# A change to a kernel

A Trainium2 kernel in raw Bass. Each change is traced through the code before it is run; then its result is given, and at the end why.

## The inputs

The reference program's inputs, by name, type and shape:

~~~text
x: float32 [6250, 128]
src: int32 [106250]
dst: int32 [106250]
edge_attr_128: float32 [106250, 128]
edge_weight: float32 [106250]
L0_gnn_W: float32 [128, 128]
L0_gnn_b: float32 [128]
L1_gnn_W1: float32 [128, 128]
L1_gnn_b1: float32 [128]
L1_gnn_W2: float32 [128, 128]
L1_gnn_b2: float32 [128]
L2_gnn_W1: float32 [384, 128]
L2_gnn_b1: float32 [128]
L2_gnn_W2: float32 [128, 128]
L2_gnn_b2: float32 [128]
L2_gnn_W3: float32 [128, 128]
L2_gnn_b3: float32 [128]
L2_gnn_Wd1: float32 [128, 512]
L2_gnn_bd1: float32 [512]
L2_gnn_Wd2: float32 [512, 128]
L2_gnn_bd2: float32 [128]
L2_gnn_g1: float32 [128]
L2_gnn_beta1: float32 [128]
L2_gnn_g2: float32 [128]
L2_gnn_beta2: float32 [128]
L3_gnn_W: float32 [256, 128]
~~~

## The kernel

This version passes the check below. Parts that the changes do not touch are left out, as marked.

~~~python
import concourse.bass as bass
from concourse import mybir
from contextlib import ExitStack
P = 128
N_NODES = 6250
N_EDGES = 106250
BLOCKS = -(-N_NODES // P)
NODES = BLOCKS * P
GROUP = 7
GROUPS = BLOCKS // GROUP
SPAN = GROUP * P
HALF = 8
BATCH = 4
ITERATIONS = -(-N_EDGES // (P * HALF * 2))
CHUNKS = ITERATIONS * HALF * 2
EDGES = CHUNKS * P
CHUNKS_AHEAD = CHUNKS + 2 * HALF
STEPS = CHUNKS // BATCH
WIDE = NODES + P
ROW = P + 1
EPS = 1e-5
TABLES = BATCH
ZERO_PARTS = 10
ZERO_COLS = WIDE * ROW // P // ZERO_PARTS
def gnn_program(nc, x, edge_attr_t, first_dst, dst_t, src_t, weight_t, w0_t, w1, w2, e_w1, e_w2, e_w3,
                e_wd1, e_wd2, w_last, row_vectors, e_b1, e_b2, e_bd1, out):
    f32, bf16, i32, u32 = mybir.dt.float32, mybir.dt.bfloat16, mybir.dt.int32, mybir.dt.uint32
    ALU = mybir.AluOpType
    ACT = mybir.ActivationFunctionType
    AX = mybir.AxisListType
    ds = bass.ds
    with ExitStack() as ctx:
        def sb(name, shape, dt=f32):
            return ctx.enter_context(nc.sbuf_tensor(name, shape, dt))
        def sem(name):
            return ctx.enter_context(nc.semaphore(name))
        def dram(name, shape, dt=f32):
            return nc.dram_tensor(name, shape, dt, kind="Internal").ap()
# ... lines 39 to 46 left out
        X = sb("X", [P, BLOCKS, P])
# ... lines 48 to 51 left out
        wt = sb("wt", [P, CHUNKS])
        first = sb("first", [1, CHUNKS], i32)
        rowI = sb("rowI", [P, CHUNKS], i32)
        dstI = rowI
# ... lines 56 to 63 left out
        WL = sb("WL", [P, 2, P])
# ... lines 65 to 79 left out
        count_row = sb("count_row", [1, WIDE])
        count = sb("count", [P, BLOCKS])
        dinv = sb("dinv", [P, BLOCKS])
        cinv = sb("cinv", [P, BLOCKS])
        space = sb("space", [P, 8 * HALF * P])
        def in_space(at, *shape):
            n = shape[0] * shape[1]
            return space[:, at:at + n].rearrange("p (a b) -> p a b", b=shape[1])
# ... lines 88 to 90 left out
        PQ = in_space(0, GROUP, 2 * P)
        HD = in_space(0, 4, SPAN)
        SG = in_space(0, TABLES, GROUP * ROW)
        S1 = acc[:, 0:GROUP * ROW]
        IX = [sb(f"IX{b}", [P, HALF], i32) for b in range(2)]
        rows3 = [sb(f"rows3{b}", [3, HALF * P], bf16) for b in range(2)]
        OT = [sb(f"OT{b}", [P, BATCH, P]) for b in range(2)]
        ET = [sb(f"ET{b}", [P, BATCH, P]) for b in range(2)]
# ... lines 99 to 103 left out
        R = [sb(f"R{b}", [P, BATCH, ROW]) for b in range(2)]
        RX = [sb(f"RX{b}", [P, BATCH], i32) for b in range(2)]
        stage = sb("stage", [P, SPAN])
        firstF = stage[0:1, 0:CHUNKS]
        A = sb("A", [P, GROUP, P])
        V = sb("V", [P, GROUP, P])
        T = sb("T", [P, GROUP, P])
        TX = sb("TX", [P, GROUP, P])
        XT = sb("XT", [P, SPAN])
        HT = V[:].rearrange("p a b -> p (a b)")
        repeats = HT[:, 0:CHUNKS]
        low_bits, high_bits = XT[:, 0:CHUNKS], HT[:, 0:CHUNKS]
        dstF = TX[:].rearrange("p a b -> p (a b)")[:, 0:CHUNKS]
        stats = [sb(f"stats{n}", [P, GROUP, 6]) for n in range(2)]
        mv = [sb(f"mv{n}", [P, GROUP, 2]) for n in range(2)]
        var = [sb(f"var{n}", [P, GROUP]) for n in range(2)]
        root = [sb(f"root{n}", [P, GROUP]) for n in range(2)]
        rstd = [sb(f"rstd{n}", [P, GROUP]) for n in range(2)]
        rstd_dinv = sb("rstd_dinv", [P, GROUP])
        degree = sb("degree", [P, GROUP])
        per_degree = sb("per_degree", [P, GROUP])
        minus_half = sb("minus_half", [P, GROUP])
        B = sb("B", [P, GROUP, P])
        ps = ctx.enter_context(nc.psum_tensor("ps", [P, 8, 512], f32))
        N_LOADS = 17 + 10
        loaded = sem("loaded")
        made_iota = sem("made_iota")
        dve_step = sem("dve_step")
        setup_bc = sem("setup_bc")
        setup_dloc = sem("setup_dloc")
        setup_tr = sem("setup_tr")
        setup_ev = sem("setup_ev")
        rows_out = sem("rows_out")
        zeroed = sem("zeroed")
        gate = {n: sem(f"gate_{n}") for n in ("pool", "act", "dve", "sp")}
        idx_ready = [[sem(f"idx_ready{k}{b}") for b in range(2)] for k in range(4)]
        gathered = [[sem(f"gathered{k}{b}") for b in range(2)] for k in range(4)]
# ... lines 141 to 151 left out
        count_in = sem("count_in")
        deg_made = sem("deg_made")
        root_made = sem("root_made")
        acc_staged = [sem(f"acc_staged{s}") for s in range(4)]
        product = [sem(f"product{s}") for s in range(5)]
        product_read = [sem(f"product_read{s}") for s in range(5)]
        var_ready = [sem(f"var_ready{s}") for s in range(6)]
        root_ready = [sem(f"root_ready{s}") for s in range(6)]
        t_ready = [sem(f"t_ready{s}") for s in range(5)]
        t_stored = [sem(f"t_stored{s}") for s in range(5)]
# ... lines 162 to 199 left out
        def bank(n, k=1):
            return ps[:, n:n + k, :].rearrange("p a b -> p (a b)")
        def blocks_of(ap, width=P, n=GROUP):
            return ap[:, 0:n * width].rearrange("p (a b) -> p a b", b=width)
        def along(ap, n=P):
            return ap.unsqueeze(2).broadcast_to([ap.shape[0], ap.shape[1], n])
        def over(ap, n):
            return ap.unsqueeze(1).broadcast_to([ap.shape[0], n, ap.shape[1]])
        def acc_group(g):
            return acc[:, ds(g * SPAN, SPAN)]
        def x_group(g):
            return X[:, ds(g * GROUP, GROUP), :]
        def window_starts(eng, kind, c, n):
            _, starts = nc.values_load_multi_w_load_instructions(
                first[0:1, ds(c, n)], engines=[kind], min_val=0, max_val=NODES - 1,
                skip_runtime_bounds_check_because="destinations are node numbers")
            return list(starts)
        class Steps:
            def __init__(self, eng):
                self.eng, self.base, self.k, self.i, self.per = eng, 0, 0, None, 0
            def __call__(self, ins):
                self.go(ins)
                self.wait(0)
            def go(self, ins):
                ins.then_inc(dve_step, 1)
                self.k += 1
            def wait(self, back):
                n = self.base + self.k - back
                self.eng.wait_ge(dve_step, n if self.i is None else self.i * self.per + n)
            def enter(self, i, per, start=0):
                self.base += self.k - start * per
                self.i, self.per, self.k = i, per, 0
                self.start = start
            def leave(self, end):
                assert self.k == self.per, (self.k, self.per)
                self.base += end * self.per
                self.i, self.k = None, 0
        @block.sync
        def _(sp):
            SP = mybir.EngineType.SP
            for tile, source in [
                (dstI[:], dst_t), (first[:], first_dst), (srcI[:, 0:CHUNKS], src_t), (wt[:], weight_t),
                (W0[:], w0_t), (W1[:], w1), (W2[:], w2),
                (EW1[:], e_w1.rearrange("(a p) n -> p a n", p=P)), (EW2[:], e_w2), (EW3[:], e_w3),
# ... lines 244 to 267 left out
            def store_groups(s, table, ready):
                rows = table[0:NODES, :].rearrange("(b p) d -> p b d", p=P)
                with sp.Fori(0, GROUPS) as g:
                    sp.wait_ge(ready, g + 1)
                    sp.dma_start(rows[:, ds(g * GROUP, GROUP), :], T[:]).then_inc(t_stored[s], 16)
            store_groups(0, table1, t_ready[0])
            store_groups(1, table2, t_ready[1])
            def load_rows3(b, c, done):
                sp.dma_start(rows3[b][:], edge_rows3[:, ds(c, HALF), :].rearrange("r c e -> r (c e)")
                             ).then_inc(done, 16)
# ... lines 278 to 292 left out
            def load_edges(i, b):
                c = i * 2 * HALF + b * HALF
                if not (type(i) is int and i == 0):
                    sp.wait_ge(h1_product, i * 4 + (2 * b - 2))
                sp.sem_inc(gate["sp"], 1)
                sp.dma_start(Gw[b].rearrange("p a b -> p (a b)"), edge_attr_t[:, ds(c * P, HALF * P)]
                             ).then_inc(e_loaded[b], 16)
                load_rows3(b, c, e_loaded[b])
                for j, n0 in enumerate(window_starts(sp, SP, c, HALF)):
                    sp.dma_start(Win[b][:, j, :], table_q[ds(n0, P), :]).then_inc(q_loaded[b], 16)
# ... lines 303 to 309 left out
            def load_last(i, b):
                c = i * 2 * HALF + b * HALF
                if not (type(i) is int and i == 0):
                    sp.wait_ge(l_bc, i * 4 + (2 * b - 2))
                load_rows3(b, c, l_rows[b])
                if not (type(i) is int and i == 0):
                    sp.wait_ge(m_product, i * 4 + (2 * b - 2))
                sp.sem_inc(gate["sp"], 1)
                for j, n0 in enumerate(window_starts(sp, SP, c, HALF)):
                    sp.dma_start(Win[b][:, j, :], table_x[ds(n0, P), :]).then_inc(l_win[b], 16)
# ... lines 320 to 326 left out
            def load_sums(g):
                sp.wait_ge(sums_used, g)
                for t in range(TABLES):
                    rows = sums_d[t][0:NODES, :].rearrange("(b p) d -> p b d", p=P)
                    sp.dma_start(SG[:, t, :].rearrange("p (a b) -> p a b", b=ROW),
                                 rows[:, ds(g * GROUP, GROUP), :]).then_inc(sums_in, 16)
# ... lines 333 to 335 left out
            sp.wait_ge(out_stored, 16 * GROUPS)
        @block.gpsimd
        def _(pool):
            nc.gpsimd.iota(iotaI, pattern=[[1, P]], base=0, channel_multiplier=0).then_inc(made_iota, 1)
            nc.gpsimd.iota(iopI[:], pattern=[[0, 1]], base=0, channel_multiplier=1).then_inc(made_iota, 1)
            nc.gpsimd.memset(zeros[:], 0.0).then_inc(made_iota, 1)
            nc.gpsimd.memset(acc[:], 0.0).then_inc(made_iota, 1)
            nc.gpsimd.memset(count_row[:], 0.0).then_inc(made_iota, 1)
            nc.gpsimd.memset(minus_half[:], -0.5).then_inc(made_iota, 1)
            nc.gpsimd.memset(srcI[:, CHUNKS:CHUNKS_AHEAD], 0).then_inc(made_iota, 1)
            pool.wait_ge(made_iota, 7)
            pool.wait_ge(loaded, 16 * N_LOADS)
            def gather_half(k, table, used, i, b):
                pool.wait_ge(idx_ready[k][b], i + 1)
                if used is not None:
                    pool.wait_ge(used[b], i)
                elif not (type(i) is int and i == 0):
                    pool.wait_ge(h1_product, i * 4 + (2 * b - 2))
                pool.sem_inc(gate["pool"], 1)
                for j in range(HALF):
                    pool.indirect_dma_start(
                        G[b][:, j, :], None, table,
                        bass.IndirectOffsetOnAxis(ap=IX[b][:, j:j + 1].bitcast(u32), axis=0),
                    ).then_inc(gathered[k][b], 16)
            def gathers(k, table, used):
                for b in range(2):
                    gather_half(k, table, used, 0, b)
                with pool.Fori(1, ITERATIONS) as i:
                    for b in range(2):
                        gather_half(k, table, used, i, b)
            def rsqrt(s, n, z):
                pool.wait_ge(var_ready[s], n + 1)
                nc.gpsimd.tensor_tensor(rstd[z][:], var[z][:], minus_half[:], ALU.pow).then_inc(root_ready[s], 1)
            gathers(0, x, scaled)
            pool.wait_ge(t_stored[0], 16 * GROUPS)
            gathers(1, table1, summed[1])
            pool.wait_ge(t_stored[1], 16 * GROUPS)
            gathers(2, table2, summed[2])
            pool.wait_ge(acc_staged[2], GROUPS)
            nc.gpsimd.memset(acc[:], 0.0).then_inc(acc_clear, 1)
            pool.wait_ge(pq_stored, 32 * GROUPS)
            gathers(3, table_p, None)
            rsqrt(3, 0, 0)
            def mlp_part(g):
                rsqrt(3, g + 1, 0)
                rsqrt(4, g * 2, 1)
                rsqrt(4, g * 2 + 1, 1)
            with pool.Fori(0, GROUPS - 1) as g:
                mlp_part(g)
            rsqrt(4, 2 * GROUPS - 2, 1)
            rsqrt(4, 2 * GROUPS - 1, 1)
            pool.wait_ge(zeroed, 16 * TABLES * ZERO_PARTS)
            with pool.Fori(0, ITERATIONS * 2) as i:
                for q in range(2):
                    t = i * 2 + q
                    pool.wait_ge(r_ready, t + 1)
                    for j in range(BATCH):
                        pool.wait_ge(scattered[j], t * 16)
                        pool.sem_inc(gate["pool"], 1)
                        pool.indirect_dma_start(
                            sums_d[j],
                            bass.IndirectOffsetOnAxis(ap=RX[q][:, j:j + 1].bitcast(u32), axis=0),
                            R[q][:, j, :], None, compute_op=ALU.add,
                        ).then_inc(scattered[j], 16)
                    pool.sem_inc(r_free, 1)
        @block.scalar
        def _(act):
            act.wait_ge(made_iota, 7)
            act.wait_ge(loaded, 16 * N_LOADS)
            def indices(k, b, i):
                nc.scalar.copy(IX[b][:], srcI[:, ds(i * 2 * HALF + b * HALF, HALF)]).then_inc(idx_ready[k][b], 1)
            def indices_ahead(k):
                for b in range(2):
                    indices(k, b, 0)
                with act.Fori(0, ITERATIONS) as i:
                    for b in range(2):
                        act.wait_ge(gathered[k][b], i * (16 * HALF) + 16 * HALF)
                        act.sem_inc(gate["act"], 1)
                        indices(k, b, i + 1)
            for b in range(2):
                indices(0, b, 0)
            with act.Fori(0, ITERATIONS) as i:
                for b in range(2):
                    act.wait_ge(gathered[0][b], i * (16 * HALF) + 16 * HALF)
                    act.sem_inc(gate["act"], 1)
                    indices(0, b, i + 1)
                    act.wait_ge(summed[0][b], i)
                    act.sem_inc(gate["act"], 1)
                    for j in range(HALF):
                        last = nc.scalar.activation(Gw[b][:, j, :], G[b][:, j, :], ACT.Copy,
                                                    scale=wt[:, ds(i * 2 * HALF + b * HALF + j, 1)])
                    last.then_inc(scaled[b], 1)
            def set_acc(s, g):
                act.wait_ge(turned[s], g + 1)
                act.sem_inc(gate["act"], 1)
                nc.scalar.copy(acc_group(g), bank(2, 2)[:, 0:SPAN]).then_inc(acc_set[s], 1)
            def stage_group(s, g):
                act.wait_ge(product[s], g)
                act.sem_inc(gate["act"], 1)
                nc.scalar.copy(stage[:], acc_group(g)).then_inc(acc_staged[s], 1)
            def group_root(s, g):
                act.wait_ge(var_ready[s], g + 1)
                nc.scalar.activation(root[0][:], var[0][:], ACT.Sqrt).then_inc(root_ready[s], 1)
            def all_added(k):
                for b in range(2):
                    act.wait_ge(added[k][b], ITERATIONS)
            all_added(0)
            stage_group(0, 0)
            stage_group(0, 1)
            group_root(0, 0)
            act.wait_ge(deg_made, 1)
            nc.scalar.activation(dinv[:], dinv[:], ACT.Sqrt).then_inc(root_made, 1)
            set_acc(0, 0)
            with act.Fori(1, GROUPS - 1) as g:
                stage_group(0, g + 1)
                group_root(0, g)
                set_acc(0, g)
            group_root(0, GROUPS - 1)
            set_acc(0, GROUPS - 1)
            for t in range(TABLES):
                parts = sums_d[t].rearrange("n d -> (n d)").rearrange("(a p f) -> a p f", p=P, f=ZERO_COLS)
                for a in range(ZERO_PARTS):
                    act.dma_start(parts[a], zeros[:]).then_inc(zeroed, 16)
            indices_ahead(1)
            all_added(1)
            stage_group(1, 0)
            with act.Fori(0, GROUPS - 1) as g:
                stage_group(1, g + 1)
                set_acc(1, g)
            set_acc(1, GROUPS - 1)
            indices_ahead(2)
            def project(g):
                act.wait_ge(turned[2], g + 1)
                act.wait_ge(pq_product, g)
                nc.scalar.copy(XT[:], bank(2, 2)[:, 0:SPAN]).then_inc(acc_set[2], 1)
                act.wait_ge(pq_product, g + 1)
                act.wait_ge(pq_stored, g * 32)
                nc.scalar.copy(PQ, bank(4, 4)[:, 0:GROUP * 2 * P].rearrange("p (a b) -> p a b", b=2 * P)
                               ).then_inc(pq_ready, 1)
            all_added(2)
            stage_group(2, 0)
            with act.Fori(0, GROUPS - 1) as g:
                stage_group(2, g + 1)
                group_root(2, g)
                project(g)
            group_root(2, GROUPS - 1)
            project(GROUPS - 1)
            def relu_h1(t, par):
                act.wait_ge(h1_product, t + 1)
                if not (type(t) is int and t < 2):
                    act.wait_ge(h2_product, t - 1)
                nc.scalar.activation(H1[par][:].rearrange("p a b -> p (a b)"), bank(2 + par), ACT.Relu,
                                     bias=eb1[:, 0:1]).then_inc(h1_ready, 1)
            def edge_iteration(i):
                for s in range(4):
                    t = i * 4 + s
                    relu_h1(t, s % 2)
                    if s % 2 == 0:
                        act.wait_ge(gathered[3][s // 2], i * (16 * HALF) + 16 * HALF)
                        act.sem_inc(gate["act"], 1)
                        indices(3, s // 2, i + 1)
            for b in range(2):
# ... lines 498 to 501 left out
            def hidden(g):
                act.wait_ge(turned[3], g + 1)
                act.wait_ge(ffn_product, g)
                nc.scalar.copy(XT[:], bank(2, 2)[:, 0:SPAN]).then_inc(acc_set[3], 1)
                for h in range(4):
                    for z in range(2):
                        act.wait_ge(hid_product, g * 8 + (2 * h + z + 1))
                        nc.scalar.activation(HD[:, h, z * (SPAN // 2):(z + 1) * (SPAN // 2)],
                                             bank(4 + z)[:, 0:SPAN // 2], ACT.Relu,
                                             bias=ebd1[:, h:h + 1]).then_inc(hid_ready, 1)
# ... lines 512 to 520 left out
            def weigh(i, q, b, t, par):
                act.wait_ge(m_product, t + 1)
                if not (type(t) is int and t < 2):
                    act.wait_ge(r_product, t - 1)
                act.sem_inc(gate["act"], 1)
                c = i * 2 * HALF + (b * HALF + q * BATCH)
                for j in range(BATCH):
                    nc.scalar.activation(Mw[par][:, j, 0:P], bank(2 + par)[:, j * P:(j + 1) * P], ACT.Copy,
                                         scale=wt[:, ds(c + j, 1)])
                nc.scalar.copy(Mw[par][:, :, P:ROW], wt[:, ds(c, BATCH)].unsqueeze(2)).then_inc(m_ready, 1)
            def evacuate_r(i, q, b, t, par):
                act.wait_ge(r_product, t + 1)
                if not (type(t) is int and t < 1):
                    act.wait_ge(r_free, t)
                act.sem_inc(gate["act"], 1)
                nc.scalar.copy(RX[par][:], rowI[:, ds(i * 2 * HALF + (b * HALF + q * BATCH), BATCH)])
                nc.scalar.copy(R[par][:], bank(4, 2).rearrange("p (a b) -> p a b", b=256)[:, :, 0:ROW]
                               ).then_inc(r_ready, 1)
            def last_iteration(i, start):
                for s in range(4):
                    t = i * 4 + s
                    weigh(i, s % 2, s // 2, t, s % 2)
                    if s == 0:
                        if not start:
                            evacuate_r(i - 1, 1, 1, t - 1, 1)
                    else:
                        evacuate_r(i, (s - 1) % 2, (s - 1) // 2, t - 1, (s - 1) % 2)
            last_iteration(0, True)
            with act.Fori(1, ITERATIONS) as i:
                last_iteration(i, False)
            evacuate_r(ITERATIONS - 1, 1, 1, STEPS - 1, 1)
            def evacuate_last(g):
                act.wait_ge(turned[4], g + 1)
                act.wait_ge(product[4], g)
                nc.scalar.copy(XT[:], bank(2, 2)[:, 0:SPAN])
                nc.scalar.copy(HT[:], bank(4, 2)[:, 0:SPAN]).then_inc(acc_set[4], 1)
            def finish(g):
                group_root(5, g)
                act.wait_ge(t_ready[4], g + 1)
                act.dma_start(out.rearrange("(b p) d -> p b d", p=P)[:, ds(g * GROUP, GROUP), :], A[:]
                              ).then_inc(out_stored, 16)
            evacuate_last(0)
            with act.Fori(0, GROUPS - 1) as g:
                evacuate_last(g + 1)
                finish(g)
            finish(GROUPS - 1)
        @block.vector
        def _(dve):
            DVE = mybir.EngineType.DVE
            step = Steps(dve)
            VB0, VB1, VB2, VB3, VBD2, VG1, VBE1, VG2, VBE2, VB2E = range(10)
            dve.wait_ge(made_iota, 2)
# ... lines 573 to 591 left out
            nc.vector.tensor_copy(dloc[:, 0:CHUNKS], dstI[:])
            nc.vector.tensor_copy(firstF, first[:]).then_inc(setup_dloc, 1)
            dve.wait_ge(setup_dloc, 1)
            dve.wait_ge(setup_bc, 1)
# ... lines 596 to 609 left out
            def make_onehot(k, i, b):
                nc.vector.tensor_tensor(O[b], over(iota[:], HALF),
                                        along(dloc[:, ds(i * 2 * HALF + b * HALF, HALF)]),
                                        ALU.is_equal).then_inc(onehot[k][b], 1)
            def sums(k):
# ... lines 615 to 617 left out
                with dve.Fori(0, ITERATIONS) as i:
                    step.enter(i, per)
                    for b in range(2):
                        c = i * 2 * HALF + b * HALF
                        dve.wait_ge(summed[k][b], i + 1)
                        starts = window_starts(dve, DVE, c, HALF)
                        def add(j):
                            step.go(nc.vector.tensor_tensor(acc[:, ds(starts[j], P)], acc[:, ds(starts[j], P)],
                                                            bank(2 * b, 2)[:, j * P:(j + 1) * P], ALU.add))
                        def add_count(j):
                            step.go(nc.vector.tensor_tensor(count_row[0:1, ds(starts[j], P)],
                                                            count_row[0:1, ds(starts[j], P)],
                                                            bank(4 + 2 * b, 2)[0:1, j * P:(j + 1) * P], ALU.add))
                        for j in range(HALF):
# ... lines 632 to 649 left out
                            if k == 2 and j in (0, 3):
                                dve.sem_inc(eq_made[j // 3], 1)
                        if k == 0:
                            step.wait(0)
                        dve.sem_inc(added[k][b], 1)
                        make_onehot(k, i + 1, b)
                    step.leave(ITERATIONS)
            def statistics(s, source, z=0):
                for j in range(GROUP):
                    last = nc.vector.bn_stats(stats[z][:, j, :], source[:, j, :])
                step(last)
                dve.sem_inc(gate["dve"], 1)
                for j in range(GROUP):
                    last = nc.vector.bn_aggr(mv[z][:, j, :], stats[z][:, j, :])
                step(last)
                nc.vector.tensor_scalar(var[z][:], mv[z][:, :, 1], EPS, None, ALU.add).then_inc(var_ready[s], 1)
            def invert_root(s, g):
                dve.wait_ge(root_ready[s], g + 1)
                step(nc.vector.reciprocal(rstd[0][:], root[0][:]))
            def normalise(to, source, z=0, scale=None):
                scale = rstd[z] if scale is None else scale
                for j in range(GROUP):
                    last = nc.vector.tensor_scalar(to[:, j, :], source[:, j, :], mv[z][:, j, 0:1], scale[:, j:j + 1],
                                                   ALU.subtract, ALU.mult)
                return last
            def scaled_by(to, source, by, g, row):
                for j in range(GROUP):
                    last = nc.vector.scalar_tensor_tensor(to[:, j, :], source[:, j, :],
                                                          by[:, ds(g * GROUP + j, 1)], vec[:, row, :],
                                                          ALU.mult, ALU.add)
                return last
            D = blocks_of(bank(0, 2))
            dve.wait_ge(made_iota, 5)
            sums(0)
            dve.sem_inc(counted, 1)
            def wait_t_free(s, g):
                dve.wait_ge(t_stored[s], g * 16)
                dve.wait_ge(turned[s], g)
            def group0(g, start):
                dve.wait_ge(t_ready[0], g)
                dve.wait_ge(product[0], g + 1)
                nc.vector.scalar_tensor_tensor(A[:], D, 0.0, x_group(g), ALU.max, ALU.add
                                               ).then_inc(product_read[0], 1)
                dve.wait_ge(product_read[0], g + 1)
                statistics(0, A[:])
                invert_root(0, g)
                normalise(x_group(g), A[:])
                if start:
                    dve.wait_ge(count_in, 16)
                    nc.vector.tensor_scalar(dinv[:], count[:], 1.0, None, ALU.add).then_inc(deg_made, 1)
                    nc.vector.reciprocal(cinv[:], count[:])
                    dve.wait_ge(root_made, 1)
                    step(nc.vector.reciprocal(dinv[:], dinv[:]))
                step(nc.vector.tensor_tensor(rstd_dinv[:], rstd[0][:], dinv[:, ds(g * GROUP, GROUP)], ALU.mult))
                wait_t_free(0, g)
                dve.sem_inc(gate["dve"], 1)
                normalise(T[:], A[:], 0, rstd_dinv).then_inc(t_ready[0], 1)
            group0(0, True)
            with dve.Fori(1, GROUPS) as g:
                step.enter(g, 4, 1)
                group0(g, False)
                step.leave(GROUPS)
            dve.wait_ge(acc_set[0], GROUPS)
            sums(1)
            with dve.Fori(0, GROUPS) as g:
                dve.wait_ge(t_ready[1], g)
                dve.wait_ge(product[1], g + 1)
                scaled_by(A[:], D, dinv, g, VB1).then_inc(product_read[1], 1)
                dve.wait_ge(product_read[1], g + 1)
                wait_t_free(1, g)
                nc.vector.scalar_tensor_tensor(T[:], A[:], 0.0, along(dinv[:, ds(g * GROUP, GROUP)]),
                                               ALU.max, ALU.mult).then_inc(t_ready[1], 1)
            dve.wait_ge(acc_set[1], GROUPS)
            sums(2)
            step(nc.vector.tensor_scalar(repeats, repeats, 1.0, None, ALU.min))
            step(nc.vector.tensor_scalar(dstF, srcF[:], -1.0, trash[:, 0:1], ALU.mult, ALU.add))
            step(nc.vector.tensor_tensor(dstF, dstF, repeats, ALU.mult))
            nc.vector.tensor_tensor(rowI[:], dstF, srcF[:], ALU.add).then_inc(row_index, 1)
            with dve.Fori(0, GROUPS) as g:
                step.enter(g, 4)
                dve.wait_ge(t_ready[2], g)
                dve.wait_ge(product[2], g + 1)
                scaled_by(A[:], D, dinv, g, VB2).then_inc(product_read[2], 1)
                dve.wait_ge(product_read[2], g + 1)
                step(nc.vector.tensor_tensor(A[:], A[:], x_group(g), ALU.add))
                statistics(2, A[:])
                invert_root(2, g)
                normalise(x_group(g), A[:])
                dve.wait_ge(turned[2], g)
                dve.sem_inc(gate["dve"], 1)
                normalise(T[:], A[:]).then_inc(t_ready[2], 1)
                step.leave(GROUPS)
            dve.wait_ge(acc_clear, 1)
            def spread(t, par):
                dve.wait_ge(e_positions, t + 1)
                if not (type(t) is int and t < 2):
                    dve.wait_ge(h1_product, t - 1)
                nc.vector.tensor_scalar(OT[par][:].rearrange("p a b -> p (a b)"), bank(par), iop[:, 0:1], None,
                                        ALU.is_equal).then_inc(ot_made, 1)
            def edge_onehot(i, b, t):
                if not (type(t) is int and t < 4):
                    dve.wait_ge(e_summed, t - 2)
                nc.vector.tensor_tensor(O[b][:], over(iota[:], HALF),
                                        along(dloc[:, ds(i * 2 * HALF + b * HALF, HALF)]),
                                        ALU.is_equal).then_inc(o_made, 1)
            def max_h2(t, par):
                dve.wait_ge(h2_product, t + 1)
                if not (type(t) is int and t < 2):
                    dve.wait_ge(e_summed, t - 1)
                nc.vector.tensor_tensor(H2[par][:], blocks_of(bank(4), P, BATCH), over(minus_b2[:], BATCH),
                                        ALU.max).then_inc(h2_ready, 1)
            def edge_adds(i, s, t):
                dve.wait_ge(e_summed, t + 1)
                starts = window_starts(dve, DVE, i * 2 * HALF + s * BATCH, BATCH)
                for j, n0 in enumerate(starts):
                    step.wait(0)
                    step.go(nc.vector.tensor_tensor(acc[:, ds(n0, P)], acc[:, ds(n0, P)],
                                                    bank(5 + s % 2)[:, j * P:(j + 1) * P], ALU.add))
                    yield
                step.wait(0)
                dve.sem_inc(e_added, 1)
            def edge_iteration(i, start, end):
                for s in range(4):
# ... lines 773 to 792 left out
            with dve.Fori(1, ITERATIONS - 1) as i:
                step.enter(i, 4 * BATCH, 1)
                edge_iteration(i, False, False)
                step.leave(ITERATIONS - 1)
# ... lines 797 to 801 left out
            MLP = blocks_of(bank(6, 2))
            def before_mlp(g):
                dve.wait_ge(product[3], g + 1)
                scaled_by(A[:], D, cinv, g, VB3).then_inc(product_read[3], 1)
                dve.wait_ge(product_read[3], g + 1)
                step(nc.vector.tensor_tensor(A[:], A[:], x_group(g), ALU.add))
                statistics(3, A[:])
            def mlp_input(g):
                dve.wait_ge(root_ready[3], g + 1)
                dve.sem_inc(gate["dve"], 1)
                step(normalise(A[:], A[:]))
                step(nc.vector.tensor_tensor(A[:], A[:], over(vec[:, VG1, :], GROUP), ALU.mult))
                dve.wait_ge(turned[3], g)
                nc.vector.tensor_tensor(V[:], A[:], over(vec[:, VBE1, :], GROUP), ALU.add).then_inc(v_ready, 1)
                dve.wait_ge(v_ready, g + 1)
            def behind_mlp(g):
                dve.wait_ge(ffn_product, g + 1)
                statistics(4, MLP, 1)
            def layer_end(g):
                dve.wait_ge(root_ready[4], g * 2 + 1)
                dve.sem_inc(gate["dve"], 1)
                normalise(B[:], MLP, 1).then_inc(ffn_read, 1)
                dve.wait_ge(ffn_read, g + 1)
# ... lines 825 to 827 left out
                statistics(4, B[:], 1)
                dve.wait_ge(root_ready[4], g * 2 + 2)
                dve.wait_ge(t_stored[3], g * 16)
                dve.sem_inc(gate["dve"], 1)
                normalise(x_group(g), B[:], 1)
                normalise(T[:], B[:], 1).then_inc(t_ready[3], 1)
# ... lines 834 to 836 left out
            with dve.Fori(0, GROUPS - 1) as g:
                step.enter(g, 3 + 2 + 2 + 5)
                before_mlp(g + 1)
                behind_mlp(g)
# ... lines 841 to 845 left out
            def last_spread(i, s, t, par):
                dve.wait_ge(l_bc, t + 1)
                if not (type(t) is int and t < 2):
                    dve.wait_ge(m_product, t - 1)
                nc.vector.tensor_scalar(OT[par][:].rearrange("p a b -> p (a b)"), bank(6 * par), iop[:, 0:1], None,
                                        ALU.is_equal).then_inc(l_ot, 1)
                if not (type(t) is int and t < 2):
                    dve.wait_ge(r_product, t - 1)
                nc.vector.tensor_tensor(ET[par][:], blocks_of(bank(6 * par + 1), P, BATCH),
                                        along(srcF[:, ds(i * 2 * HALF + s * BATCH, BATCH)]), ALU.is_equal
                                        ).then_inc(l_eq, 1)
# ... lines 857 to 861 left out
            def mean_rows(g):
                dve.wait_ge(sums_in, g * (16 * TABLES) + 16 * TABLES)
                nc.vector.tensor_reduce(S1, SG.rearrange("p t n -> p n t"), axis=AX.X, op=ALU.add
                                        ).then_inc(sums_used, 1)
                dve.wait_ge(sums_used, g + 1)
                S1v = S1.rearrange("p (a b) -> p a b", b=ROW)
                step(nc.vector.tensor_scalar(degree[:], S1v[:, :, P], 1e-6, None, ALU.add))
                step(nc.vector.reciprocal(per_degree[:], degree[:]))
                dve.wait_ge(turned[4], g)
                dve.sem_inc(gate["dve"], 1)
                nc.vector.tensor_copy(T[:], x_group(g))
                nc.vector.tensor_tensor(TX[:], S1v[:, :, 0:P], along(per_degree[:]), ALU.mult).then_inc(tx_ready, 1)
                dve.wait_ge(tx_ready, g + 1)
            def result(g):
                dve.wait_ge(product[4], g + 1)
                dve.wait_ge(out_stored, g * 16)
                nc.vector.tensor_tensor(A[:], D, x_group(g), ALU.add).then_inc(product_read[4], 1)
                dve.wait_ge(product_read[4], g + 1)
                statistics(5, A[:])
                invert_root(5, g)
                dve.sem_inc(gate["dve"], 1)
                normalise(A[:], A[:]).then_inc(t_ready[4], 1)
            mean_rows(0)
            with dve.Fori(0, GROUPS - 1) as g:
                step.enter(g, 2 + 3)
                mean_rows(g + 1)
                result(g)
                step.leave(GROUPS - 1)
            result(GROUPS - 1)
        @block.tensor
        def _(pe):
            mm = nc.tensor.matmul
            pe.wait_ge(setup_dloc, 1)
            half_c = CHUNKS // 2
            for z in range(2):
                last = mm(bank(z)[:, 0:half_c], ones[0:1, :], firstF[0:1, z * half_c:(z + 1) * half_c],
                          start=True, stop=True)
            last.then_inc(setup_bc, 1)
            pe.wait_ge(setup_dloc, 2)
# ... lines 901 to 931 left out
            def dense(s, weight, g):
                pe.wait_ge(acc_staged[s], g + 1)
                pe.wait_ge(product_read[s], g)
                for j in range(GROUP):
                    if s == 0:
                        mm(bank(0, 2)[:, j * P:(j + 1) * P], ones[0:1, :], vec[0:1, 0, :], start=True, stop=False)
                    last = mm(bank(0, 2)[:, j * P:(j + 1) * P], stage[:, j * P:(j + 1) * P], weight[:],
                              start=(s != 0), stop=True)
                last.then_inc(product[s], 1)
            def turn(s, tile, ready, n, at=2):
                for j in range(GROUP):
                    last = nc.tensor.transpose(bank(at, 2)[:, j * P:(j + 1) * P], tile[:, j, :], ident[:])
                return last
            def skewed(s, weight, tail):
                dense(s, weight, 0)
                with pe.Fori(0, GROUPS - 1) as g:
                    dense(s, weight, g + 1)
                    tail(g)
                tail(GROUPS - 1)
            def tail_t(s):
                def tail(g):
                    pe.wait_ge(t_ready[s], g + 1)
                    pe.wait_ge(acc_set[s], g)
                    turn(s, T, None, g).then_inc(turned[s], 1)
                return tail
            def tail_pq(g):
                tail_t(2)(g)
                pe.wait_ge(acc_set[2], g + 1)
                pe.wait_ge(pq_ready, g)
                for j in range(GROUP):
                    last = mm(bank(4, 4)[:, j * 256:(j + 1) * 256], XT[:, j * P:(j + 1) * P],
                              EW1[:, 1:3, :].rearrange("p a b -> p (a b)"), start=True, stop=True)
                last.then_inc(pq_product, 1)
# ... lines 965 to 971 left out
            def spread_positions(i, b, q, t, par):
                pe.wait_ge(e_loaded[b], i * 32 + 32)
                if not (type(t) is int and t < 2):
                    pe.wait_ge(ot_made, t - 1)
                mm(bank(par), pick_dst[:], rows3[b][:, q * 512:(q + 1) * 512], start=True, stop=True
                   ).then_inc(e_positions, 1)
            def first_product(i, b, q, t, par):
                pe.wait_ge(ot_made, t + 1)
                pe.wait_ge(gathered[3][b], i * (16 * HALF) + 16 * HALF)
                pe.wait_ge(q_loaded[b], i * (16 * HALF) + 16 * HALF)
                if not (type(t) is int and t < 2):
                    pe.wait_ge(h1_ready, t - 1)
                for j in range(BATCH):
                    to = bank(2 + par)[:, j * P:(j + 1) * P]
                    mm(to, G[b][:, q * BATCH + j, :], ident[:], start=True, stop=False, is_transpose=True)
                    mm(to, EW1[:, 0, :], Gw[b][:, q * BATCH + j, :], start=False, stop=False)
                    last = mm(to, Win[b][:, q * BATCH + j, :], OT[par][:, j, :], start=False, stop=True)
                last.then_inc(h1_product, 1)
            def second_product(t, par):
                pe.wait_ge(h1_ready, t + 1)
                if not (type(t) is int and t < 1):
                    pe.wait_ge(h2_ready, t)
                for j in range(BATCH):
                    to = bank(4)[:, j * P:(j + 1) * P]
                    last = mm(to, H1[par][:, j, :], EW2[:], start=True, stop=True)
                last.then_inc(h2_product, 1)
            def window_sums(i, b, q, t, par):
                pe.wait_ge(h2_ready, t + 1)
                pe.wait_ge(o_made, i * 2 + (b + 1))
                if not (type(t) is int and t < 2):
                    pe.wait_ge(e_added, t - 1)
                for j in range(BATCH):
                    last = mm(bank(5 + par)[:, j * P:(j + 1) * P], H2[par][:, j, :], O[b][:, q * BATCH + j, :],
                              start=True, stop=True)
                last.then_inc(e_summed, 1)
# ... lines 1007 to 1052 left out
            def last_bc(i, b, q, t):
                pe.wait_ge(l_rows[b], i * 16 + 16)
                if not (type(t) is int and t < 2):
                    pe.wait_ge(l_eq, t - 1)
                mm(bank(6 * q), pick_dst[:], rows3[b][:, q * 512:(q + 1) * 512], start=True, stop=True)
                mm(bank(6 * q + 1), pick_src[:], rows3[b][:, q * 512:(q + 1) * 512], start=True, stop=True
                   ).then_inc(l_bc, 1)
            def last_rows(i, b, q, t, par):
                pe.wait_ge(l_ot, t + 1)
                pe.wait_ge(l_win[b], i * (16 * HALF) + 16 * HALF)
                if not (type(t) is int and t < 2):
                    pe.wait_ge(m_ready, t - 1)
                for j in range(BATCH):
                    last = mm(bank(2 + par)[:, j * P:(j + 1) * P], OT[par][:, j, :], Win[b][:, q * BATCH + j, :],
                              start=True, stop=True)
                last.then_inc(m_product, 1)
            def last_merge(t, par):
                pe.wait_ge(m_ready, t + 1)
                pe.wait_ge(l_eq, t + 1)
                if not (type(t) is int and t < 1):
                    pe.wait_ge(r_ready, t)
                for j in range(BATCH):
                    last = mm(bank(4, 2)[:, j * 256:j * 256 + ROW], ET[par][:, j, :], Mw[par][:, j, :],
                              start=True, stop=True)
                last.then_inc(r_product, 1)
            def last_iteration(i, start, end):
                for s in range(4):
                    t = i * 4 + s
                    if s < 3:
                        last_bc(i, (s + 1) // 2, (s + 1) % 2, t + 1)
                    elif not end:
                        last_bc(i + 1, 0, 0, t + 1)
                    last_rows(i, s // 2, s % 2, t, s % 2)
                    if not (start and s == 0):
                        last_merge(t - 1, (s + 1) % 2)
# ... lines 1088 to 1093 left out
            def turn_last(g):
                pe.wait_ge(tx_ready, g + 1)
                pe.wait_ge(acc_set[4], g)
                for j in range(GROUP):
                    nc.tensor.transpose(bank(2, 2)[:, j * P:(j + 1) * P], T[:, j, :], ident[:])
                    last = nc.tensor.transpose(bank(4, 2)[:, j * P:(j + 1) * P], TX[:, j, :], ident[:])
                last.then_inc(turned[4], 1)
# ... lines 1101 to 1109 left out
def kernel(**inputs):
# ... lines 1111 to 1138 left out
    for name, value in arrays.items():
        feeds[f"in_{name}"] = np.ascontiguousarray(value)
        args.append(nc.dram_tensor(f"in_{name}", value.shape, mybir.dt.from_np(value.dtype),
                                   kind="ExternalInput").ap())
    args.append(nc.dram_tensor("out_x", (NODES, P), mybir.dt.float32, kind="ExternalOutput").ap())
# ... lines 1144 to 1147 left out
~~~

## The check

Each version is built for the chip and then run in the instruction-level simulator with its race detector on. The run must end, and the outputs must be finite and agree with the reference within bounds. A version can fail by a data race, a semaphore race, a deadlock, NaN or inf, wrong values, a read of memory that it has not written, or a refusal by the build. The simulator fills memory that was never written with NaN and refuses most reads of bytes that still belong to an earlier tile.

## Change 1, to the kernel above

~~~diff
--- before.py
+++ after.py
@@ -117,12 +117,11 @@
         stats = [sb(f"stats{n}", [P, GROUP, 6]) for n in range(2)]
         mv = [sb(f"mv{n}", [P, GROUP, 2]) for n in range(2)]
         var = [sb(f"var{n}", [P, GROUP]) for n in range(2)]
-        root = [sb(f"root{n}", [P, GROUP]) for n in range(2)]
         rstd = [sb(f"rstd{n}", [P, GROUP]) for n in range(2)]
         rstd_dinv = sb("rstd_dinv", [P, GROUP])
         degree = sb("degree", [P, GROUP])
         per_degree = sb("per_degree", [P, GROUP])
-        minus_half = sb("minus_half", [P, GROUP])
+        minus_half = sb("minus_half", [P, BLOCKS])
         B = sb("B", [P, GROUP, P])
         ps = ctx.enter_context(nc.psum_tensor("ps", [P, 8, 512], f32))
         N_LOADS = 17 + 10
@@ -365,12 +364,20 @@
                         gather_half(k, table, used, i, b)
             def rsqrt(s, n, z):
                 pool.wait_ge(var_ready[s], n + 1)
-                nc.gpsimd.tensor_tensor(rstd[z][:], var[z][:], minus_half[:], ALU.pow).then_inc(root_ready[s], 1)
+                nc.gpsimd.tensor_tensor(rstd[z][:], var[z][:], minus_half[:, 0:GROUP], ALU.pow).then_inc(root_ready[s], 1)
+            def rsqrts(s, first):
+                with pool.Fori(first, GROUPS) as g:
+                    rsqrt(s, g, 0)
             gathers(0, x, scaled)
+            rsqrt(0, 0, 0)
+            pool.wait_ge(deg_made, 1)
+            nc.gpsimd.tensor_tensor(dinv[:], dinv[:], minus_half[:], ALU.pow).then_inc(root_made, 1)
+            rsqrts(0, 1)
             pool.wait_ge(t_stored[0], 16 * GROUPS)
             gathers(1, table1, summed[1])
             pool.wait_ge(t_stored[1], 16 * GROUPS)
             gathers(2, table2, summed[2])
+            rsqrts(2, 0)
             pool.wait_ge(acc_staged[2], GROUPS)
             nc.gpsimd.memset(acc[:], 0.0).then_inc(acc_clear, 1)
             pool.wait_ge(pq_stored, 32 * GROUPS)
@@ -398,6 +405,7 @@
                             R[q][:, j, :], None, compute_op=ALU.add,
                         ).then_inc(scattered[j], 16)
                     pool.sem_inc(r_free, 1)
+            rsqrts(5, 0)
         @block.scalar
         def _(act):
             act.wait_ge(made_iota, 7)
@@ -433,24 +441,16 @@
                 act.wait_ge(product[s], g)
                 act.sem_inc(gate["act"], 1)
                 nc.scalar.copy(stage[:], acc_group(g)).then_inc(acc_staged[s], 1)
-            def group_root(s, g):
-                act.wait_ge(var_ready[s], g + 1)
-                nc.scalar.activation(root[0][:], var[0][:], ACT.Sqrt).then_inc(root_ready[s], 1)
             def all_added(k):
                 for b in range(2):
                     act.wait_ge(added[k][b], ITERATIONS)
             all_added(0)
             stage_group(0, 0)
             stage_group(0, 1)
-            group_root(0, 0)
-            act.wait_ge(deg_made, 1)
-            nc.scalar.activation(dinv[:], dinv[:], ACT.Sqrt).then_inc(root_made, 1)
             set_acc(0, 0)
             with act.Fori(1, GROUPS - 1) as g:
                 stage_group(0, g + 1)
-                group_root(0, g)
                 set_acc(0, g)
-            group_root(0, GROUPS - 1)
             set_acc(0, GROUPS - 1)
             for t in range(TABLES):
                 parts = sums_d[t].rearrange("n d -> (n d)").rearrange("(a p f) -> a p f", p=P, f=ZERO_COLS)
@@ -476,9 +476,7 @@
             stage_group(2, 0)
             with act.Fori(0, GROUPS - 1) as g:
                 stage_group(2, g + 1)
-                group_root(2, g)
                 project(g)
-            group_root(2, GROUPS - 1)
             project(GROUPS - 1)
             def relu_h1(t, par):
                 act.wait_ge(h1_product, t + 1)
@@ -555,7 +553,6 @@
                 nc.scalar.copy(XT[:], bank(2, 2)[:, 0:SPAN])
                 nc.scalar.copy(HT[:], bank(4, 2)[:, 0:SPAN]).then_inc(acc_set[4], 1)
             def finish(g):
-                group_root(5, g)
                 act.wait_ge(t_ready[4], g + 1)
                 act.dma_start(out.rearrange("(b p) d -> p b d", p=P)[:, ds(g * GROUP, GROUP), :], A[:]
                               ).then_inc(out_stored, 16)
@@ -663,9 +660,9 @@
                     last = nc.vector.bn_aggr(mv[z][:, j, :], stats[z][:, j, :])
                 step(last)
                 nc.vector.tensor_scalar(var[z][:], mv[z][:, :, 1], EPS, None, ALU.add).then_inc(var_ready[s], 1)
-            def invert_root(s, g):
+            def root_of(s, g):
                 dve.wait_ge(root_ready[s], g + 1)
-                step(nc.vector.reciprocal(rstd[0][:], root[0][:]))
+                dve.sem_inc(gate["dve"], 1)
             def normalise(to, source, z=0, scale=None):
                 scale = rstd[z] if scale is None else scale
                 for j in range(GROUP):
@@ -692,21 +689,20 @@
                                                ).then_inc(product_read[0], 1)
                 dve.wait_ge(product_read[0], g + 1)
                 statistics(0, A[:])
-                invert_root(0, g)
+                root_of(0, g)
                 normalise(x_group(g), A[:])
                 if start:
                     dve.wait_ge(count_in, 16)
                     nc.vector.tensor_scalar(dinv[:], count[:], 1.0, None, ALU.add).then_inc(deg_made, 1)
                     nc.vector.reciprocal(cinv[:], count[:])
                     dve.wait_ge(root_made, 1)
-                    step(nc.vector.reciprocal(dinv[:], dinv[:]))
                 step(nc.vector.tensor_tensor(rstd_dinv[:], rstd[0][:], dinv[:, ds(g * GROUP, GROUP)], ALU.mult))
                 wait_t_free(0, g)
                 dve.sem_inc(gate["dve"], 1)
                 normalise(T[:], A[:], 0, rstd_dinv).then_inc(t_ready[0], 1)
             group0(0, True)
             with dve.Fori(1, GROUPS) as g:
-                step.enter(g, 4, 1)
+                step.enter(g, 3, 1)
                 group0(g, False)
                 step.leave(GROUPS)
             dve.wait_ge(acc_set[0], GROUPS)
@@ -726,14 +722,14 @@
             step(nc.vector.tensor_tensor(dstF, dstF, repeats, ALU.mult))
             nc.vector.tensor_tensor(rowI[:], dstF, srcF[:], ALU.add).then_inc(row_index, 1)
             with dve.Fori(0, GROUPS) as g:
-                step.enter(g, 4)
+                step.enter(g, 3)
                 dve.wait_ge(t_ready[2], g)
                 dve.wait_ge(product[2], g + 1)
                 scaled_by(A[:], D, dinv, g, VB2).then_inc(product_read[2], 1)
                 dve.wait_ge(product_read[2], g + 1)
                 step(nc.vector.tensor_tensor(A[:], A[:], x_group(g), ALU.add))
                 statistics(2, A[:])
-                invert_root(2, g)
+                root_of(2, g)
                 normalise(x_group(g), A[:])
                 dve.wait_ge(turned[2], g)
                 dve.sem_inc(gate["dve"], 1)
@@ -878,12 +874,11 @@
                 nc.vector.tensor_tensor(A[:], D, x_group(g), ALU.add).then_inc(product_read[4], 1)
                 dve.wait_ge(product_read[4], g + 1)
                 statistics(5, A[:])
-                invert_root(5, g)
-                dve.sem_inc(gate["dve"], 1)
+                root_of(5, g)
                 normalise(A[:], A[:]).then_inc(t_ready[4], 1)
             mean_rows(0)
             with dve.Fori(0, GROUPS - 1) as g:
-                step.enter(g, 2 + 3)
+                step.enter(g, 2 + 2)
                 mean_rows(g + 1)
                 result(g)
                 step.leave(GROUPS - 1)
~~~

### Trace

1. The hunks in order.
 - Buffers: `root` goes; `minus_half` grows from [128, 7] to [128, 49].
 - Pool: `rsqrt` reads `minus_half[:, 0:GROUP]`; new `rsqrts(s, first)`; new calls for s=0 (with an in-place pow on `dinv`), s=2 and s=5.
 - Scalar: `group_root`, its calls and the `dinv` Sqrt go.
 - Vector: `invert_root` becomes `root_of` (wait plus a `gate["dve"]` increment); the reciprocal of `dinv` goes; `enter` counts change 4→3, 4→3, 5→4.

2. Sizes. BLOCKS = ceil(6250/128) = 49, GROUPS = 7. `minus_half` adds 42·4 = 168 bytes per partition and the two `root` tensors return 56, so the net is 112 bytes before any padding. The total cannot be formed, since allocations are left out.

3. Operands. In `rsqrt`, `rstd[z]`, `var[z]` and `minus_half[:, 0:7]` are all [128, 7] f32 in SBUF. The new pow on `dinv` has three [128, 49] f32 SBUF operands. The Trainium skill bars GpSimd from PSUM, and no PSUM operand occurs. `ALU.pow` is the op that `rsqrt(3, …)` already issues on this engine. All 49 columns of `minus_half` are written by `memset(minus_half[:], -0.5)`, and Pool passes `wait_ge(made_iota, 7)` before any use. The parameter `first` shadows a tensor only inside `rsqrts`, which does not need it.

4. Step counts. s=0 loop: `statistics` has two steps and `rstd_dinv` one, which makes 3. s=2: the add of `x_group` is one and `statistics` two, again 3. s=5: `mean_rows(g+1)` has two and `result` two, matching `2 + 2`. For s=0, `enter(g, 3, 1)` sets base += k − 3; at g=1 the first wait is old k − 3 + 3 + 1, the true next value. At g=6 the fifteen steps of g=1..5 have been added. `leave(7)` adds 21 to a base lowered by 3, a net 18 for six trips. The assertions and waits agree.

5. Does the `dinv` handoff order everything? Vector writes `dinv = count + 1` with `.then_inc(deg_made, 1)`. Pool waits `deg_made` ≥ 1, raises it in place to −0.5 and increments `root_made`. Vector waits `root_made` ≥ 1 before the `rstd_dinv` product that reads `dinv`. Pool is past `rsqrt(0, 0, 0)` by then, because Vector needed `root_ready[0]` ≥ 1 to get there. Later reads in s=0, 1 and 2 follow that wait on Vector. The value is (count+1)^−0.5 with a base of at least 1, so it is finite and equal to the former reciprocal of a root. The removed step also stood behind `cinv`; that is read first in `before_mlp`, many completed waits later.

6. Is `rstd[0]` ready when read? Pool's write increments `root_ready[s]`; `root_of` waits for g+1 and puts a gate instruction behind it before the run of `normalise` instructions. That run also reads `mv[0]`, whose last write was followed by `step(last)`. The removed step waited for the reciprocal, which no longer exists. At g=0 the wait is for 1, at g=3 for 4, at g=6 for 7; the Pool calls cover n = 0..6 once each for s=0 (0 alone, then 1..6), s=2 and s=5.

7. Can Pool overwrite `rstd[0]` while Vector still reads the previous group? This write now crosses engines.
 - s=0, g=3: Pool waits `var_ready[0]` ≥ 4. Before that increment Vector passed `wait_ge(t_ready[0], 3)`, set by the last `normalise` of group 2. Its `x_group` reads come earlier on the same engine, whose queue is strict FIFO by the Trainium skill's PSUM page, and the `rstd_dinv` read was itself waited for by `step`.
 - s=2: `dve.wait_ge(t_ready[2], g)` does the same.
 - s=5: `result(g)` waits `out_stored` ≥ 16g; the output DMA waited `t_ready[4]` ≥ g, which the last `normalise` of the previous group sets.

8. Phase changes. s=0 to s=2: Pool itself waits `t_stored[0]` ≥ 112, downstream of `t_ready[0]` = 7. s=2 to s=3: Pool waits `pq_stored` ≥ 224, downstream of `turned[2]` and `t_ready[2]` = 7. s=3 to s=5: Pool has passed `rsqrt(4, 12, 1)`, whose statistics lie behind `ffn_product` of the last group, hence behind `v_ready` from `mlp_input(6)`; the s=5 input also comes through the scatter. The remaining hazard on `var[0]`, Vector writing group g+1 while Pool reads group g, is closed by `root_ready[s]` having reached g+1.

9. Deadlock in Pool's order?
 - s=0: after `gathers(0)` Pool waits on `var_ready[0]`. Vector's groups need `product[0]`, `count_in`, `turned[0]` and `t_stored[0]`, from Tensor and sync, with Scalar's `acc_staged[0]` and `acc_set[0]` upstream; none needs a later Pool instruction. Formerly Pool idled at `t_stored[0]` here.
 - s=2: Vector needs `turned[2]`; Tensor needs `acc_set[2]` and `pq_ready`; Scalar's `project` needs `pq_stored`. No link reaches `acc_clear` or `gathers(3)`, which follow on Pool; Vector waits `acc_clear` only after the s=2 loop.
 - s=5: it stands after the whole scatter loop, whose completion `sums_d` loads require, and nothing on Pool follows.
No cycle forms.

10. Does Scalar lose a needed wait with `group_root`? `set_acc(0, g)` still waits `turned[0]` ≥ g+1, downstream of `t_ready[0]` and so of the old `var_ready[0]`. `project(g)` writes `XT`, and `PQ` in `space`; the trailing `make_onehot(2, ITERATIONS, b)` is issued after `added`, so `all_added(2)` alone would not cover it if its `O` shared bytes with `PQ`. But `turned[2]` ≥ 1 needs `t_ready[2]` = 1, issued on Vector after those one-hots, and that wait remains. `stage_group` keeps `product[s]` ≥ g, which guards `stage`. `finish` keeps `t_ready[4]`, later than `var_ready[5]`.

11. Semaphores. `root_ready[0]`, `[2]`, `[5]` and `root_made` now have increments from Pool alone, where they had Scalar alone. Each `var_ready[0]`, `[2]` and `[5]` increment comes from Vector, which cannot run ahead because `root_of` holds it. The printed code has no remaining use of `root`, `group_root` or `invert_root`. Parts of `layer_end` and other pieces are left out.

12. Weighing. No fault emerges. The riskiest new access is Pool's write of `rstd[0]` against Vector's preceding-group reads; in s=0 it is closed by `dve.wait_ge(t_ready[0], g)` ahead of `var_ready`. The in-place `dinv` pow is bracketed by `deg_made` and `root_made`. The forecast is that this version ends, free of races, with values in bounds.

Verdict before the run: it passes the check (chance of passing: 90 in 100).

### Result

The version passed the check.

## Why change 1 passed

A near version deadlocked:

~~~text
DeadlockException: Deadlock detected!
simulate(): machine quiescent with 6 timeline(s) still parked — deadlock:
  Core 0: DVE waits for an instruction of its own.
  The program has branches, so an instruction said to be still to come may never run.
  Core 0: DVE is stuck at I-2643 (EventSemaphore, just before kernel.py:660): dve_step (Sem102) is 1675 and must be >= 1678. DVE I-2637 (BNStats, kernel.py:656) adds 1 on each pass of its loop, and DVE is stuck in that loop at I-2643; 132 more instructions would add to it.
[cut]
~~~

From that version to this one:

~~~diff
--- before.py
+++ after.py
@@ -703,5 +703,5 @@
             group0(0, True)
             with dve.Fori(1, GROUPS) as g:
-                step.enter(g, 3)
+                step.enter(g, 3, 1)
                 group0(g, False)
                 step.leave(GROUPS)
~~~

The count could most easily have broken in the s=0 loop. `invert_root` and its step are gone, so each trip of `group0(g, False)` has three counted steps, two in `statistics` and one for `rstd_dinv`. The loop `dve.Fori(1, GROUPS)` starts at 1, and `wait` asks for `self.i * self.per + n`. At g=1 that already contains one trip of 3 that never ran. The line `step.enter(g, 3, 1)` removes it through `self.base += self.k - start * per`.

The near version differs only in `step.enter(g, 3)`, with `start` 0. Its waits in that loop are 3 too high from the first trip. The message shows it: `dve_step` is 1675 and must be at least 1678, the missing 3, with DVE parked just after `BNStats`, the first counted step of `statistics`. No other engine increments `dve_step`, and Vector itself cannot go past its own wait, so it hangs. The rule comes from the `Steps` code: `start` must be the loop's first index and `per` its steps per trip.

For the new cross-engine handoffs, `root_of` waits on `root_ready[s]`. `deg_made` and `root_made` bracket the in-place `dinv` power. `dve.wait_ge(t_ready[0], g)` holds the next overwrite of `rstd[0]`.

The trace in hindsight. Step 4 decided it: it counted 3 steps per trip, took `base += k − 3`, and reached a net 18 over six trips, all of which recount correctly. Some closings rest partly on left-out lines: step 8 takes `ffn_product` to lie behind `v_ready`; step 9 places the source of `count_in` and what the `sums_d` loads wait for; step 10 takes the trailing one-hots as possible neighbours of `PQ` in `space`. The pass settles these doubts for the simulator only. The chip was not run.

To carry over. When a change removes a counted step from a loop whose waits use index times steps per trip, recount `per` and check that the base subtracts the trips before a loop that starts above 0.
